# A change to a kernel

A Trainium2 kernel in raw Bass. Each change is traced through the code before it is run; then its result is given, and at the end why.

## The inputs

The reference program's inputs, by name, type and shape:

~~~text
x: float32 [32, 64, 128]
ctx_1024: float32 [32, 1601, 128]
mask_BxS2_bk0: bool [32, 1601]
L0_xattn_ln_x_g: float32 [128]
L0_xattn_ln_x_b: float32 [128]
L0_xattn_ln_l_g: float32 [128]
L0_xattn_ln_l_b: float32 [128]
L0_xattn_Wq: float32 [128, 1024]
L0_xattn_Wkv: float32 [128, 2048]
L0_xattn_Wout: float32 [1024, 128]
L0_xattn_ln_o_g: float32 [128]
L0_xattn_ln_o_b: float32 [128]
L0_attn_Wq: float32 [128, 128]
L0_attn_bq: float32 [128]
L0_attn_Wk: float32 [128, 128]
L0_attn_bk: float32 [128]
L0_attn_Wv: float32 [128, 128]
L0_attn_bv: float32 [128]
L0_attn_Wo: float32 [128, 128]
L0_attn_bo: float32 [128]
L0_attn_slopes: float32 [16]
L0_ffn_clip_x: float32 [1]
L0_ffn_clip_down: float32 [1]
L0_ffn_w_gate: float32 [352, 128]
L0_ffn_w_up: float32 [352, 128]
L0_ffn_w_down: float32 [128, 352]
~~~

## The kernel

This version passes the check below. Parts that the changes do not touch are left out, as marked.

~~~python
from contextlib import ExitStack
import numpy as np
import concourse.bass as bass
from concourse import mybir
F32 = mybir.dt.float32
F16 = mybir.dt.float16
BF16 = mybir.dt.bfloat16
U8 = mybir.dt.uint8
I32 = mybir.dt.int32
ALU = mybir.AluOpType
ACT = mybir.ActivationFunctionType
AX = mybir.AxisListType
B, M, N, D, H, E = 32, 64, 1601, 128, 16, 64
HQ = H * M
PAIRS = B // 2
P = 128
HALF = HQ // 2
LAG = 2
RING = 4
SRING = 2
EPS = 1e-5
AH, AE = 16, 8
FF = 352
FC = [(0, 128), (128, 128), (256, 96)]
TOK = B * M
MAGIC = 12582912.0
QMAX = 127.0
NEG16, NEG32 = -60000.0, -1e30
LATE = dict(scales=4, round=[5, 6], awT=8, fwT=[9, 10], fwdT=11, wdrow=12)
class Plan:
    def __init__(self, first, at):
        self.FIRST, self.KEYS = first, N - first
        self.FULL = self.KEYS // P
        self.TAIL = self.KEYS - self.FULL * P
        self.CH = self.FULL + 1
        self.TILES = self.CH + 1
        self.PAIRED = self.TAIL <= 64
        self.CTX_DMAS = 3 if self.PAIRED else 2
        self.LAT = 1 if self.PAIRED else 2
        self.steps = []
        for tile in range(self.TILES):
            self.steps += [(tile, None)] if self.PAIRED and tile < 2 else [(tile, 0), (tile, 1)]
        self.STEPS = len(self.steps)
        self.GROUPS = -(-self.CH // 4)
        self.PARTS = self.KEYS // 512 + 1
        self.JOB_T, self.JOB_Q = 0, self.GROUPS
        self.JOB_MAX = self.JOB_Q + 4
        self.JOB_MT = self.JOB_MAX + 8 * self.PARTS
        self.JOBS = self.JOB_MT + 1
        self.at = at
        self.POOL_LO = [t for t in range(self.STEPS) if t not in at["DVE_LO"]]
    def rows(self, t):
        tile, half = self.steps[t]
        return P if half is None or tile > 1 else (M, self.TAIL)[tile]
    def chunk(self, tile):
        return self.CH - 1 if tile == 1 else tile - 2
    def jobs_at(self, t):
        steps = self.at["T"] + self.at["Q"] + self.at["MAX"] + [self.at["MT"]]
        return [j for j, step in enumerate(steps) if step == t]
WHOLE = Plan(0, dict(
    STATS={14: (0, 5), 15: (5, 9), 16: (9, 13)}, AGGR=17, RSTD=18, XHAT=20, MASK=21,
    T=[0.5, 1.5, 2.5, 3.5], Q=[4.5, 5.5, 6.5, 7.5], XT=8, XLO={9: (0, 3), 10: (3, 6), 11: (6, 9), 12: (9, 11), 13: (11, 13)},
    MAX=[11 + m // 3 + 0.5 * (m % 3 > 0) for m in range(32)], MT=23,
    DVE_LO=[4, 5, 6, 7], RDEN=8, UN=12,
    PROJ=[14, 15, 16, 17], M0=19, P0=19, X1=21, M1=22, P1=23, XH=24, XHT=25, XHT_OUT=26, QKV=27, QKV_OUT=28,
    VBLK=29, KEXP=[30, 31], SC=[34, 36], ALIBI=[35, 37], SHIFT=38, EXP=40, PT=[41, 43], PT_OUT=[42, 44],
    PV=45, CX=47, CXT=48, CXT_OUT=49, WO=50, X2=51, P2=51, XF=53))
WINDOW = Plan(N - 448, dict(
    STATS={2: (0, 4)}, AGGR=2, RSTD=3, XHAT=6, MASK=6,
    T=[0], Q=[0, 1, 1, 1.5], XT=2, XLO={3: (0, 4)}, MAX=[2, 2.5, 3, 3.5, 4, 4.5, 4.5, 5], MT=5.5,
    DVE_LO=[], RDEN=3, UN=6,
    PROJ=[7, 8], M0=9, P0=9, X1=10, M1=10, P1=11, XH=13, XHT=14, XHT_OUT=14, QKV=15, QKV_OUT=15,
    VBLK=16, KEXP=[16, 17], SC=[18, 21], ALIBI=[18, 22], SHIFT=22, EXP=23, PT=[24, 25], PT_OUT=[24, 25],
    PV=26, CX=27, CXT=28, CXT_OUT=28, WO=29, X2=30, P2=30, XF=31))
def program(nc, x, ctx, mask, lnx_g, lnx_b, lnl_g, lnl_b, wq, wkv, wout, lno_g, lno_b,
            a_wq, a_bq, a_wk, a_bk, a_wv, a_bv, a_wo, a_bo, slopes, clip_x, clip_d, w_gate, w_up, w_down, out):
    es = ExitStack()
    with es:
        sb = lambda name, shape, dt: es.enter_context(nc.sbuf_tensor(name, shape, dt))
        def happened(value):
            return not isinstance(value, int) or value > 0
        s_a_hi = es.enter_context(nc.semaphore("a_hi"))
        s_amax_ready = es.enter_context(nc.semaphore("amax_ready"))
        s_consts = es.enter_context(nc.semaphore("consts"))
        s_ctx_moments = es.enter_context(nc.semaphore("ctx_moments"))
        s_ctx_rstd = es.enter_context(nc.semaphore("ctx_rstd"))
        s_ctx_ve = es.enter_context(nc.semaphore("ctx_ve"))
        s_cxT_ready = es.enter_context(nc.semaphore("cxT_ready"))
        s_cx_ready = es.enter_context(nc.semaphore("cx_ready"))
        s_den_loaded = es.enter_context(nc.semaphore("den_loaded"))
        s_den_stored = es.enter_context(nc.semaphore("den_stored"))
        s_diag_ready = es.enter_context(nc.semaphore("diag_ready"))
        s_down_made = es.enter_context(nc.semaphore("down_made"))
        s_dsum_ready = es.enter_context(nc.semaphore("dsum_ready"))
        s_den_col = es.enter_context(nc.semaphore("den_col"))
        s_lnT_loaded = es.enter_context(nc.semaphore("lnT_loaded"))
        s_early_max = es.enter_context(nc.semaphore("early_max"))
        s_early_top = es.enter_context(nc.semaphore("early_top"))
        s_early_ready = es.enter_context(nc.semaphore("early_ready"))
        s_dve_link = es.enter_context(nc.semaphore("dve_link"))
        s_ff_jobs = es.enter_context(nc.semaphore("ff_jobs"))
        s_fwq_ready = es.enter_context(nc.semaphore("fwq_ready"))
        s_gate_made = es.enter_context(nc.semaphore("gate_made"))
        s_h_ready = es.enter_context(nc.semaphore("h_ready"))
        s_h_rounded = es.enter_context(nc.semaphore("h_rounded"))
        s_hmax_row = es.enter_context(nc.semaphore("hmax_row"))
        s_hmax_one = es.enter_context(nc.semaphore("hmax_one"))
        s_hgmax_ready = es.enter_context(nc.semaphore("hgmax_ready"))
        s_hmax_ready = es.enter_context(nc.semaphore("hmax_ready"))
        s_hq_ready = es.enter_context(nc.semaphore("hq_ready"))
        s_hscale_ready = es.enter_context(nc.semaphore("hscale_ready"))
        s_ident = es.enter_context(nc.semaphore("ident"))
        s_ident_cast = es.enter_context(nc.semaphore("ident_cast"))
        s_in_aw = es.enter_context(nc.semaphore("in_aw"))
        s_in_fw = es.enter_context(nc.semaphore("in_fw"))
        s_in_lat = es.enter_context(nc.semaphore("in_lat"))
        s_in_small = es.enter_context(nc.semaphore("in_small"))
        s_in_wq = es.enter_context(nc.semaphore("in_wq"))
        s_in_wkv = es.enter_context(nc.semaphore("in_wkv"))
        s_in_wout = es.enter_context(nc.semaphore("in_wout"))
        s_in_rows = es.enter_context(nc.semaphore("in_rows"))
        s_maps_ready = es.enter_context(nc.semaphore("maps_ready"))
        s_late_made = es.enter_context(nc.semaphore("late_made"))
        s_late_act = es.enter_context(nc.semaphore("late_act"))
        s_late_dve = es.enter_context(nc.semaphore("late_dve"))
        s_jobs_made = es.enter_context(nc.semaphore("jobs_made"))
        s_jobs_taken = es.enter_context(nc.semaphore("jobs_taken"))
        s_kexp_ready = es.enter_context(nc.semaphore("kexp_ready"))
        s_lat_loaded = [es.enter_context(nc.semaphore(f"lat_loaded{k}")) for k in range(2)]
        s_lat_moments = es.enter_context(nc.semaphore("lat_moments"))
        s_lat_rstd = es.enter_context(nc.semaphore("lat_rstd"))
        s_lat_stored = es.enter_context(nc.semaphore("lat_stored"))
        s_lat_ve = es.enter_context(nc.semaphore("lat_ve"))
        s_lhat_ready = es.enter_context(nc.semaphore("lhat_ready"))
        s_lnT_ready = es.enter_context(nc.semaphore("lnT_ready"))
        s_lt_ready = es.enter_context(nc.semaphore("lt_ready"))
        s_mask32_ready = es.enter_context(nc.semaphore("mask32_ready"))
        s_mask_col = es.enter_context(nc.semaphore("mask_col"))
        s_maskbias_ready = es.enter_context(nc.semaphore("maskbias_ready"))
        s_negm_ready = es.enter_context(nc.semaphore("negm_ready"))
        s_out_stored = es.enter_context(nc.semaphore("out_stored"))
        s_pT_ready = es.enter_context(nc.semaphore("pT_ready"))
        s_pair_done = es.enter_context(nc.semaphore("pair_done"))
        s_moments_a = es.enter_context(nc.semaphore("moments_a"))
        s_moments_b = es.enter_context(nc.semaphore("moments_b"))
        s_rstd_a = es.enter_context(nc.semaphore("rstd_a"))
        s_rstd_b = es.enter_context(nc.semaphore("rstd_b"))
        s_ve_a = es.enter_context(nc.semaphore("ve_a"))
        s_ve_b = es.enter_context(nc.semaphore("ve_b"))
        s_pool_c = es.enter_context(nc.semaphore("pool_c"))
        s_probs_hi_ready = es.enter_context(nc.semaphore("probs_hi_ready"))
        s_probs_lo_dve = es.enter_context(nc.semaphore("probs_lo_dve"))
        s_probs_lo_pool = es.enter_context(nc.semaphore("probs_lo_pool"))
        s_probs_ready = es.enter_context(nc.semaphore("probs_ready"))
        s_qk_hi = es.enter_context(nc.semaphore("qk_hi"))
        s_qk_ready = es.enter_context(nc.semaphore("qk_ready"))
        s_raw_zero = es.enter_context(nc.semaphore("raw_zero"))
        s_rden_ready = es.enter_context(nc.semaphore("rden_ready"))
        s_scores_ready = es.enter_context(nc.semaphore("scores_ready"))
        s_sden_ready = es.enter_context(nc.semaphore("sden_ready"))
        s_attn_a = es.enter_context(nc.semaphore("attn_a"))
        s_attn_b = es.enter_context(nc.semaphore("attn_b"))
        s_self_scores = es.enter_context(nc.semaphore("self_scores"))
        s_setup_act = es.enter_context(nc.semaphore("setup_act"))
        s_setup_dve = es.enter_context(nc.semaphore("setup_dve"))
        s_setup_made = es.enter_context(nc.semaphore("setup_made"))
        s_sgu_ready = es.enter_context(nc.semaphore("sgu_ready"))
        s_shift_loaded = es.enter_context(nc.semaphore("shift_loaded"))
        s_sig_e = es.enter_context(nc.semaphore("sig_e"))
        s_silu_ready = es.enter_context(nc.semaphore("silu_ready"))
        s_smax_ready = es.enter_context(nc.semaphore("smax_ready"))
        s_sprobs_ready = es.enter_context(nc.semaphore("sprobs_ready"))
        s_x1_link = es.enter_context(nc.semaphore("x1_link"))
        s_xf_ready = es.enter_context(nc.semaphore("xf_ready"))
        s_tsc_shifted = es.enter_context(nc.semaphore("tsc_shifted"))
        s_uc_copied = es.enter_context(nc.semaphore("uc_copied"))
        s_ul_copied = es.enter_context(nc.semaphore("ul_copied"))
        s_un_ready = es.enter_context(nc.semaphore("un_ready"))
        s_up_made = es.enter_context(nc.semaphore("up_made"))
        s_values_done = es.enter_context(nc.semaphore("values_done"))
        s_vblk_ready = es.enter_context(nc.semaphore("vblk_ready"))
        s_x1_ready = es.enter_context(nc.semaphore("x1_ready"))
        s_x2_ready = es.enter_context(nc.semaphore("x2_ready"))
        s_x_loaded = es.enter_context(nc.semaphore("x_loaded"))
        s_xhT_ready = es.enter_context(nc.semaphore("xhT_ready"))
        s_xh_ready = es.enter_context(nc.semaphore("xh_ready"))
        s_xhat_ready = es.enter_context(nc.semaphore("xhat_ready"))
        s_xmax_row = es.enter_context(nc.semaphore("xmax_row"))
        s_xmax_one = es.enter_context(nc.semaphore("xmax_one"))
        s_xmax_ready = es.enter_context(nc.semaphore("xmax_ready"))
        s_xqT_ready = es.enter_context(nc.semaphore("xqT_ready"))
        s_xq_ready = es.enter_context(nc.semaphore("xq_ready"))
        s_xt_hi_ready = es.enter_context(nc.semaphore("xt_hi_ready"))
        s_xtT_hi = es.enter_context(nc.semaphore("xtT_hi"))
        s_xt_lo_ready = es.enter_context(nc.semaphore("xt_lo_ready"))
        s_y_ready = es.enter_context(nc.semaphore("y_ready"))
        s_ctx_loaded = [es.enter_context(nc.semaphore(f"ctx_loaded{k}")) for k in range(2)]
        lnT_dram = nc.dram_tensor("lnT_dram", [2, D, TOK], F16).ap()
        ltT_dram = nc.dram_tensor("ltT_dram", [2, D, TOK], F16).ap()
        lt_dram = nc.dram_tensor("lt_dram", [TOK, 2, D], F16).ap()
        den_dram = nc.dram_tensor("den_dram", [2, HQ], F32).ap()
        raw = sb("raw", [P, 2, WHOLE.CH, D], F32)
        xt_h = sb("xt_h", [P, 2, WHOLE.CH, D], F16)
        xt_l = sb("xt_l", [P, 2, WHOLE.CH, D], F16)
        xtT_h = sb("xtT_h", [P, 2, WHOLE.CH * P], F16)
        xtT_l = sb("xtT_l", [P, 2, WHOLE.CH * P], F16)
        qkc_h = sb("qkc_h", [P, 2, HQ], F16)
        qkc_l = sb("qkc_l", [P, 2, HQ], F16)
        qkl_h = sb("qkl_h", [P, HQ], F16)
        qkl_l = sb("qkl_l", [P, HQ], F16)
        mrow = sb("mrow", [1, HQ], F16)
        mT = sb("mT", [8, P], F16)
        mx = sb("mx", [P, 8, 4], F32)
        negm = sb("negm", [P, 8], F32)
        maskbias = sb("maskbias", [P, 2, WHOLE.CH], F32)
        p32 = sb("p32", [P, RING, HALF], F32)
        p_h = sb("p_h", [P, RING, HALF], F16)
        p_l = sb("p_l", [P, RING, HALF], F16)
        lnT = sb("lnT", [P, 2, M], F16)
        ltT = sb("ltT", [P, 2, 2, M], F16)
        lt = sb("lt", [P, 2, 2, D], F16)
        st = sb("st", [P, WHOLE.CH, 6], F32)
        mv = sb("mv", [P, WHOLE.CH, 2], F32)
        ve = sb("ve", [P, WHOLE.CH], F32)
        rstd = sb("rstd", [P, WHOLE.CH], F32)
        a_h = sb("a_h", [P, 2, H, D], F16)
        a_l = sb("a_l", [P, 2, H, D], F16)
        b_w = sb("b_w", [P, 2, H, D], F32)
        arena = sb("arena", [P, 14336], F32)
        x2_all = sb("x2_all", [P, PAIRS, D], F32)
        xf_all = sb("xf_all", [P, PAIRS, D], F32)
        amax = sb("amax", [P, PAIRS], F32)
        xpair = sb("xpair", [P, D], F32)
        def words(at, *shape):
            n = int(np.prod(shape))
            v = arena[:, at:at + n]
            if len(shape) == 2:
                v = v.rearrange("p (a b) -> p a b", a=shape[0])
            if len(shape) == 3:
                v = v.rearrange("p (a b c) -> p a b c", a=shape[0], b=shape[1])
            return v
        wq_sb, wkv_sb = words(0, 1024), words(1024, 2048)
        wqT = words(3072, 8, D)
        wkF = [words(4096, 8, D), words(5120, 8, D)]
        wvF = [words(6144, 8, D), words(7168, 8, D)]
        fold_map = words(8192, 4, D)
        wout_sb = words(10240, 8, D)
        lat = words(11264, PAIRS, D)
        lt_hi = words(13312, 1024).bitcast(F16).rearrange("p (a b) -> p a b", a=PAIRS)
        lt_lo = words(8704, 1024).bitcast(F16).rearrange("p (a b) -> p a b", a=PAIRS)
        lnT32 = words(0, 1024).rearrange("p (a b) -> p a b", a=2)
        mask32 = p32[0:B, :, :].rearrange("p a b -> p (a b)")[:, 0:N + M]
        mask8 = qkl_l[:, :].bitcast(U8)[0:B, 0:N]
        fw = words(10240, 768).rearrange("p (g c n) -> p g c n", g=2, c=3)
        aw = words(11008, 4, D)
        fwd = words(11520, FF)
        diag = words(11872, D)
        lnT_all = x2_all[:, :, :].rearrange("p a b -> p (a b)").bitcast(F16).rearrange("p (a b) -> p a b", a=2)
        ltT_all = xf_all[:, :, :].rearrange("p a b -> p (a b)").bitcast(F16).rearrange("p (a b) -> p a b", a=2)
        u_c = words(0, HQ)
        u_l = words(1024, 2, HQ)
        rdenb = words(4096, HQ)
        un = words(6144, 2, H, 2 * M)
        kexp = words(10240, 2, AH, M)
        tsc = words(12288, AH, M)
        pT = words(13312, 8, P)
        hT = words(0, 3, TOK)
        xq32 = words(6144, 2048)
        hq = words(8192, 3072).bitcast(BF16).rearrange("p (a b) -> p a b", a=3)
        xq = words(11264, 1024).bitcast(BF16).rearrange("p (a b) -> p a b", a=PAIRS)
        xqT = words(12288, 1024).bitcast(BF16)
        sil = words(13312, 2, 512)
        yout = raw[:, :, :, :].rearrange("p a c d -> p (a c d)")[:, 0:2048].rearrange("p (a b) -> p a b", a=4)
# ... lines 274 to 327 left out
        bank = [es.enter_context(nc.psum_tensor(f"bank{k}", [P, 512], F32)) for k in range(8)]
        ubank, sbank, jbank, abank = bank[0:2], bank[2:4], bank[4:6], bank[6:8]
        SETUP = ([("wq", 0), ("wq", 1), ("early", 0)] + [("wk", k) for k in range(4)] + [("A", k) for k in range(8)]
                 + [("wv", k) for k in range(4)] + [("B", k) for k in range(8)]
                 + [("lnT", k) for k in range(4)] + [("mask", WINDOW), ("mask", WHOLE)] + [("ltT", k) for k in range(4)])
        LAST = {"wq": "act", "wk": "act", "wv": "act", "B": "act", "ltT": "act",
                "early": "dve", "A": "dve", "mask": "dve", "lnT": "dve"}
        def setup_done(kind, k):
            q = SETUP.index((kind, k))
            who = LAST[kind]
            return {"act": s_setup_act, "dve": s_setup_dve}[who], sum(LAST[j] == who for j, _ in SETUP[:q + 1])
        def setup_bank(kind, k):
            return bank[SETUP.index((kind, k)) % 8]
        def setup_made(kind, k):
            return SETUP.index((kind, k)) + 1
        def head_of(hg, c):
            return 2 * (4 * (hg // 2) + c) + hg % 2
        def heads_of(t, k):
            cl, hg = divmod(k, 4)
            return t[:, cl, 8 * (hg // 2) + hg % 2:8 * (hg // 2) + 8:2, :]
        by_head = lambda bk: bk[:, :].rearrange("p (h d) -> p h d", h=4)
        SETUP_ACT = sum(LAST[j] == "act" for j, _ in SETUP)
        SETUP_DVE = sum(LAST[j] == "dve" for j, _ in SETUP)
        def rest_done(plan, b, t, back):
            t -= back
            if t < 0:
                b, t = b - 1, t + plan.STEPS
            if t in plan.at["DVE_LO"]:
                return s_probs_lo_dve, b * len(plan.at["DVE_LO"]) + plan.at["DVE_LO"].index(t) + 1
            return s_probs_lo_pool, b * len(plan.POOL_LO) + plan.POOL_LO.index(t) + 1
        def slot_of(plan, k, t):
            return (k * plan.STEPS + t) % RING
        def background(plan, i, since, s, tail):
            for back in range(2):
                if since > back:
                    tail(plan, i - 1 - back, s + back * 2 * plan.STEPS)
        def drain_pairs(plan, tail):
            for s in range(4 * plan.STEPS):
                if s < 2 * plan.STEPS:
                    tail(plan, PAIRS - 1, s)
                    tail(plan, PAIRS - 2, s + 2 * plan.STEPS)
                else:
                    tail(plan, PAIRS - 1, s)
# ... lines 371 to 373 left out
            def load_ctx(plan, b, par):
                mid = plan.FIRST + plan.FULL * P
                sp.dma_start(raw[:, par, 0:plan.FULL, :], ctx[bass.ds(b, 1), plan.FIRST:mid, :].rearrange("o (p c) d -> (o p) c d", c=plan.FULL)).then_inc(s_ctx_loaded[par], 16)
                for half in range(2 if plan.PAIRED else 1):
                    sp.dma_start(raw[M * half:M * half + plan.TAIL, par, plan.FULL, :], ctx[bass.ds(b, 1), mid:N, :].rearrange("o p d -> (o p) d")).then_inc(s_ctx_loaded[par], 16)
            def load_queries(n):
                sp.dma_start(lnT[:, :, :], lnT_dram[:, :, bass.ds(n * M, M)].rearrange("s d q -> d s q")).then_inc(s_lnT_loaded, 16)
            def load_latents(n, par):
                cols_of = bass.ds(n * M, M)
                sp.dma_start(ltT[:, par, :, :], ltT_dram[:, :, cols_of].rearrange("s d q -> d s q")).then_inc(s_lat_loaded[par], 16)
                for half in range(2):
                    sp.dma_start(lt[M * half:M * half + M, par, :, :], lt_dram[cols_of, :, :]).then_inc(s_lat_loaded[par], 16)
            def load_rows(plan, n, par):
                sp.wait_ge(s_jobs_made, n * plan.JOBS + plan.JOB_MT)
                sp.dma_start(xtT_h[127:128, par, 0:plan.CH * P], onesrow[:, 0:plan.CH * P]).then_inc(s_shift_loaded, 16)
                sp.wait_ge(s_jobs_taken, n * plan.JOBS + plan.JOBS)
                sp.dma_start(mrow[0:1, :], mT[:, :]).then_inc(s_shift_loaded, 16)
                sp.dma_start(qkc_h[127:128, par, :], mT[:, :]).then_inc(s_shift_loaded, 16)
            def den_rows(b, par):
                sp.wait_ge(s_ul_copied, 2 * b + 2)
                sp.wait_ge(s_uc_copied, 2 * b + 2)
                if happened(b):
                    sp.wait_ge(s_rden_ready, b)
                sp.dma_start(dcol[:, 0, :], u_c[127:128, :]).then_inc(s_den_col, 16)
                sp.dma_start(dcol[:, 1, :], u_l[127:128, par, :]).then_inc(s_den_col, 16)
            def rden_rows(b, par):
                sp.wait_ge(s_rden_ready, b + 1)
                sp.dma_start(den_dram[par, :].rearrange("(p c) -> p c", p=P), rcol[:, :]).then_inc(s_den_stored, 16)
                sp.wait_ge(s_den_stored, 16 * b + 16)
                if happened(b):
                    sp.wait_ge(s_un_ready, b)
                sp.dma_start(rdenb, den_dram[par, :].partition_broadcast(P)).then_inc(s_den_loaded, 16)
            def load_x(p):
                if happened(p):
                    sp.wait_ge(s_x1_ready, p)
                sp.dma_start(xpair[:, :], x[bass.ds(p * 2, 2), :, :].rearrange("b q d -> (b q) d")).then_inc(s_x_loaded, 16)
# ... lines 410 to 489 left out
        def _(pool):
# ... lines 491 to 526 left out
            def ahead(plan, n, par, t):
                at, CH = plan.at, plan.CH
                if t == at["RSTD"]:
                    pool.wait_ge(s_ctx_moments, n + 1)
                    g.tensor_tensor(ve[:, 0:CH], mv[:, 0:CH, 1], epsrow[:, 0:CH], ALU.add).then_inc(s_ctx_ve, 1)
                    pool.wait_ge(s_ctx_ve, n + 1)
                    g.tensor_tensor(rstd[:, 0:CH], ve[:, 0:CH], nhalf[:, 0:CH], ALU.pow).then_inc(s_ctx_rstd, 1)
                if t == at["MASK"]:
                    pool.wait_ge(s_xhat_ready, n + 1)
                    g.tensor_copy(raw[:, par, 0:CH, 127:128], mask_row[plan][:, bass.ds(n, 1), :].rearrange("p o c -> p c o")).then_inc(s_mask_col, 1)
            def prep(plan, n, par, t):
                at, CH = plan.at, plan.CH
                if t == at["XT"]:
                    g.tensor_copy(maskbias[:, par, 0:CH], mask_bias[plan][:, bass.ds(n, 1), :].rearrange("p o c -> p (o c)")).then_inc(s_maskbias_ready, 1)
                if t in at["XLO"]:
                    c0, c1 = at["XLO"][t]
                    pool.wait_ge(s_xt_hi_ready, n + 1)
                    op = g.tensor_tensor(xt_l[:, par, c0:c1, 0:127], raw[:, par, c0:c1, 0:127], xt_h[:, par, c0:c1, 0:127], ALU.subtract)
                    if c1 == CH:
                        op.then_inc(s_xt_lo_ready, 1)
            def rest(plan, i, k, t):
                if t in plan.at["DVE_LO"]:
                    return
                gg, r, slot = (i * 2 + k) * plan.STEPS + t, plan.rows(t), slot_of(plan, k, t)
                pool.wait_ge(s_probs_hi_ready, gg + 1)
                g.tensor_tensor(p_l[0:r, slot, :], p32[0:r, slot, :], p_h[0:r, slot, :], ALU.subtract).then_inc(s_probs_lo_pool, 1)
            def tail(plan, p, s):
                at = plan.at
                if s in (at["P0"], at["P1"]):
# ... lines 556 to 559 left out
                    g.tensor_tensor(srs[:, r:r + 1], sve[:, r:r + 1], nhalf[:, 0:1], ALU.pow).then_inc(s_rstd_a, 1)
                if s in at["KEXP"]:
                    k = at["KEXP"].index(s)
                    pool.wait_ge(s_qk_ready, p + 1)
                    if happened(2 * p):
                        pool.wait_ge(s_self_scores, 2 * p)
                    g.tensor_tensor(kexp[:, k, :, :], kT[:, k * M:k * M + M].unsqueeze(1).to_broadcast([P, AH, M]),
                                    blockmask[:, :].unsqueeze(2).to_broadcast([P, AH, M]), ALU.mult).then_inc(s_kexp_ready, 1)
                if s == at["SHIFT"]:
                    pool.wait_ge(s_smax_ready, p + 1)
                    g.tensor_tensor(tsc[:, :, :], tsc[:, :, :], smax[:, :].unsqueeze(2).to_broadcast([P, AH, M]), ALU.subtract).then_inc(s_tsc_shifted, 1)
# ... lines 571 to 581 left out
                def body(i, since, last):
                    for s in range(2 * plan.STEPS):
                        k, t = divmod(s, plan.STEPS)
                        rest(plan, i, k, t)
                        if not (last and k == 1):
                            prep(plan, i * 2 + k + 1, 1 - k, t)
                        if not last:
                            ahead(plan, i * 2 + k + 2, k, t)
                        background(plan, i, since, s, tail)
# ... lines 591 to 602 left out
        def _(act):
# ... lines 604 to 630 left out
            def late_weights(s):
                if s == 1:
                    act.wait_ge(s_in_rows, 9 * 16)
                    a.activation(sig[:, :], clip_row[:, :], ACT.Exp, scale=-1.0).then_inc(s_sig_e, 1)
                if s == LATE["awT"]:
                    act.wait_ge(s_late_made, 1)
                    a.activation(awT[:, :, :].rearrange("p k d -> p (k d)"), abank[0][:, :], ACT.Copy).then_inc(s_late_act, 1)
# ... lines 638 to 655 left out
            def probs(plan, i, k, t):
                b = i * 2 + k
                gg, tile, r, slot = b * plan.STEPS + t, plan.steps[t][0], plan.rows(t), slot_of(plan, k, t)
                act.wait_ge(s_scores_ready, gg + 1)
                formed, count = rest_done(plan, b, t, RING)
                if happened(count):
                    act.wait_ge(formed, count)
                if t == plan.LAT:
                    act.wait_ge(s_maskbias_ready, b + 1)
                bias = zrow[0:r, :] if tile == 0 else maskbias[0:r, k, plan.chunk(tile):plan.chunk(tile) + 1]
                a.activation(p32[0:r, slot, :], sbank[t % SRING][0:r, :], ACT.Exp, bias=bias).then_inc(s_probs_ready, 1)
            def heads(plan, i, k, t):
                gg, r, slot = (i * 2 + k) * plan.STEPS + t, plan.rows(t), slot_of(plan, k, t)
                act.wait_ge(s_probs_ready, gg + 1)
                if happened(gg - RING + 1):
                    act.wait_ge(s_values_done, gg - RING + 1)
                a.activation(p_h[0:r, slot, :], p32[0:r, slot, :], ACT.Copy).then_inc(s_probs_hi_ready, 1)
            def copy_context_part(plan, b, h):
                act.wait_ge(s_values_done, b * plan.STEPS + plan.STEPS - 1 + h)
                if happened(b):
                    act.wait_ge(s_un_ready, b)
                a.activation(u_c[:, HALF * h:HALF * h + HALF], ubank[h][:, :], ACT.Copy).then_inc(s_uc_copied, 1)
            def copy_latents_part(plan, b, k, h):
                act.wait_ge(s_values_done, b * plan.STEPS + min(h + 1, plan.LAT))
                if happened(b - 1):
                    act.wait_ge(s_un_ready, b - 1)
                a.activation(u_l[:, k, HALF * h:HALF * h + HALF], ubank[h][:, :], ACT.Copy).then_inc(s_ul_copied, 1)
            def tail(plan, p, s):
# ... lines 684 to 687 left out
                if s == at["QKV_OUT"]:
# ... lines 689 to 692 left out
                    a.activation(kT[:, :], abank[0][:, P:2 * P], ACT.Identity, bias=cols["bk"][:, :]).then_inc(s_qk_ready, 1)
                if s == at["EXP"]:
                    act.wait_ge(s_tsc_shifted, p + 1)
                    flat = tsc[:, :, :].rearrange("p h k -> p (h k)")
                    a.activation(flat, flat, ACT.Exp).then_inc(s_sprobs_ready, 1)
                if s in at["PT_OUT"]:
                    m = at["PT_OUT"].index(s)
                    act.wait_ge(s_attn_b, p * 7 + 3 + m)
                    a.activation(pT[:, 4 * m:4 * m + 4, :].rearrange("p h q -> p (h q)"), abank[1][:, :], ACT.Copy).then_inc(s_pT_ready, 1)
# ... lines 702 to 760 left out
        def _(pe):
# ... lines 762 to 874 left out
            def prep(plan, n, par, t):
                for j in plan.jobs_at(t):
                    job(plan, n, par, j)
# ... lines 878 to 926 left out
            def tail(plan, p, s):
# ... lines 928 to 943 left out
                if s == at["QKV"]:
# ... lines 945 to 950 left out
                    op.then_inc(s_attn_a, 1)
                if s in at["SC"]:
                    hf = at["SC"].index(s)
                    pe.wait_ge(s_kexp_ready, 2 * p + 2)
                    if hf == 0 and happened(p):
# ... lines 956 to 961 left out
                    op.then_inc(s_attn_b, 1)
                if s in at["PT"]:
                    m = at["PT"].index(s)
                    pe.wait_ge(s_sprobs_ready, p + 1)
                    if m == 1:
# ... lines 967 to 1053 left out
        def _(dve):
            v = nc.vector
            def link(op):
                link.count += 1
                op.then_inc(s_dve_link, 1)
                dve.wait_ge(s_dve_link, link.count)
            link.count = 0
            dve.wait_ge(s_in_lat, 16)
            def lat_moments():
                for c in range(PAIRS):
                    op = v.bn_stats(sst[:, c, :], lat[:, c, :])
                link(op)
                for c in range(PAIRS):
                    op = v.bn_aggr(smv[:, c, :], sst[:, c, :])
                op.then_inc(s_lat_moments, 1)
            def lat_centred():
                for c in range(PAIRS):
                    op = v.tensor_scalar(lat[:, c, :], lat[:, c, :], smv[:, c, 0:1], srs[:, c:c + 1], ALU.subtract, ALU.mult)
                return op
# ... lines 1073 to 1125 left out
            def round8(dst, src, inv, rws, tmp):
                link(v.tensor_scalar(tmp, src, inv, MAGIC, ALU.mult, ALU.add))
                link(v.tensor_scalar(tmp, tmp, MAGIC, QMAX, ALU.subtract, ALU.min))
                return v.tensor_scalar(dst, tmp, -QMAX - 1.0, None, ALU.max)
# ... lines 1130 to 1169 left out
            def ahead(plan, n, par, t):
                at, CH = plan.at, plan.CH
                if t in at["STATS"]:
                    if t == min(at["STATS"]):
                        dve.wait_ge(s_ctx_loaded[par], ctx_count(plan, n, par))
                        if happened(n):
                            dve.wait_ge(s_ctx_rstd, n)
                    for c in range(*at["STATS"][t]):
                        v.bn_stats(st[:, c, :], raw[:, par, c, :])
                if t == at["AGGR"]:
                    dve.drain()
                    for c in range(CH):
                        op = v.bn_aggr(mv[:, c, :], st[:, c, :])
                    op.then_inc(s_ctx_moments, 1)
                if t == at["XHAT"]:
                    dve.wait_ge(s_ctx_rstd, n + 1)
                    for c in range(CH):
# ... lines 1187 to 1222 left out
            def ctx_count(plan, n, par):
                return (n - par) * 8 * plan.CTX_DMAS + 16 * plan.CTX_DMAS
            def rest(plan, i, k, t):
                if t in plan.at["DVE_LO"]:
                    gg, r, slot = (i * 2 + k) * plan.STEPS + t, plan.rows(t), slot_of(plan, k, t)
                    dve.wait_ge(s_probs_hi_ready, gg + 1)
                    v.tensor_tensor(p_l[0:r, slot, :], p32[0:r, slot, :], p_h[0:r, slot, :], ALU.subtract).then_inc(s_probs_lo_dve, 1)
# ... lines 1230 to 1245 left out
            def moments(src, r):
                v.bn_stats(sst[:, r, :], src)
                dve.drain()
                return v.bn_aggr(smv[:, r, :], sst[:, r, :])
            def centred(dst, src, r):
                return v.tensor_scalar(dst, src, smv[:, r, 0:1], srs[:, r:r + 1], ALU.subtract, ALU.mult)
            def tail(plan, p, s):
# ... lines 1253 to 1269 left out
                if s == at["XH"]:
                    dve.wait_ge(s_rstd_a, p * 2 + 2)
                    centred(xh[:, :], x1[:, :], 1).then_inc(s_xh_ready, 1)
                if s == at["VBLK"]:
                    v.tensor_tensor(x1b[:, :], x1[:, :], rows["abo"][:, :], ALU.add)
                    dve.wait_ge(s_qk_ready, p + 1)
# ... lines 1276 to 1281 left out
                    op.then_inc(s_vblk_ready, 1)
                if s in at["ALIBI"]:
                    hf = at["ALIBI"].index(s)
                    dve.wait_ge(s_attn_b, p * 7 + 1 + hf)
                    v.scalar_tensor_tensor(tsc[:, 8 * hf:8 * hf + 8, :], abank[1][:, :].rearrange("p (h k) -> p h k", k=M), AE ** -0.5,
# ... lines 1287 to 1392 left out
_INS = ["x", "ctx_1024", "mask_BxS2_bk0", "L0_xattn_ln_x_g", "L0_xattn_ln_x_b", "L0_xattn_ln_l_g", "L0_xattn_ln_l_b",
# ... lines 1394 to 1396 left out
def kernel(**inputs):
    import concourse.bacc as bacc
    from concourse.bass_utils import run_bass_kernel_spmd
    nc = bacc.Bacc("TRN2", target_bir_lowering=False, num_devices=1)
    arrays, args = {}, []
    for name in _INS:
        a = np.ascontiguousarray(inputs[name])
        arrays[f"in_{name}"] = a
        args.append(nc.dram_tensor(f"in_{name}", a.shape, mybir.dt.from_np(a.dtype), kind="ExternalInput").ap())
    out = nc.dram_tensor("out", (B, M, D), F32, kind="ExternalOutput").ap()
    program(nc, *args, out)
    return run_bass_kernel_spmd(nc, [arrays], core_ids=[0]).results[0]["out"]
~~~

## The check

Each version is built for the chip and then run in the instruction-level simulator with its race detector on. The run must end, and the outputs must be finite and agree with the reference within bounds. A version can fail by a data race, a semaphore race, a deadlock, NaN or inf, wrong values, a read of memory that it has not written, or a refusal by the build. The simulator fills memory that was never written with NaN and refuses most reads of bytes that still belong to an earlier tile.

## Change 1, to the kernel above

~~~diff
--- before.py
+++ after.py
@@ -70,7 +70,7 @@
     T=[0], Q=[0, 1, 1, 1.5], XT=2, XLO={3: (0, 4)}, MAX=[2, 2.5, 3, 3.5, 4, 4.5, 4.5, 5], MT=5.5,
     DVE_LO=[], RDEN=3, UN=6,
     PROJ=[7, 8], M0=9, P0=9, X1=10, M1=10, P1=11, XH=13, XHT=14, XHT_OUT=14, QKV=15, QKV_OUT=15,
-    VBLK=16, KEXP=[16, 17], SC=[18, 21], ALIBI=[18, 22], SHIFT=22, EXP=23, PT=[24, 25], PT_OUT=[24, 25],
+    VBLK=16, KEXP=[16, 16], SC=[17, 21], ALIBI=[18, 22], SHIFT=22, EXP=23, PT=[24, 25], PT_OUT=[24, 25],
     PV=26, CX=27, CXT=28, CXT_OUT=28, WO=29, X2=30, P2=30, XF=31))
 def program(nc, x, ctx, mask, lnx_g, lnx_b, lnl_g, lnl_b, wq, wkv, wout, lno_g, lno_b,
             a_wq, a_bq, a_wk, a_bk, a_wv, a_bv, a_wo, a_bo, slopes, clip_x, clip_d, w_gate, w_up, w_down, out):
~~~

### Trace

1. One hunk, in `WINDOW`'s schedule table: `KEXP=[16, 17]` becomes `KEXP=[16, 16]`, and `SC=[18, 21]` becomes `SC=[17, 21]`. `WHOLE` is not altered. Touched through these names: Pool's writes of `kexp[:, 0]` and `kexp[:, 1]`, semaphore `s_kexp_ready`, PE's self-attention score matmuls, which wait on it, and their bank, which `ALIBI` reads as `abank[1]`. No shape or allocation changes.

2. Window geometry. KEYS = 448, FULL = 3, TAIL = 64, CH = 4, TILES = 5, PAIRED is true. `steps` has 1 + 1 + 2·3 = 8 entries, so STEPS = 8 and a body has 16 sub-steps. `background` calls `tail(plan, i - 1 - back, s + back * 2 * plan.STEPS)`: in body i, sub-step s runs tail s of pair i-1, then tail s+16 of pair i-2. Tail steps 16 and 17 of pair 0 therefore fall in body 2, sub-steps 0 and 1.

3. The earlier score step: does SC at 17 come ahead of its producers in program order? KEXP sits at 16, on Pool, and the wait `pe.wait_ge(s_kexp_ready, 2 * p + 2)` guards it. Moving PE to 17 is only a matter of position, provided the count reaches 2p+2 from instructions that can all execute without PE passing that wait. That is the question for the next steps.

4. The duplicated entry on Pool. The lines are `if s in at["KEXP"]:` and `k = at["KEXP"].index(s)`. Formerly s = 16 gave k = 0 and s = 17 gave k = 1, two multiplies and two increments per pair. Now at s = 16 the membership test holds once, and `index(16)` on `[16, 16]` returns the first position, 0. At s = 17 the test is false. The body contains a single `g.tensor_tensor(kexp[:, k, :, :], ...)` with `.then_inc(s_kexp_ready, 1)` and no loop over k. So each pair yields one increment, and `kexp[:, 1]` is not written by this code in the window plan.

5. Does some other line supply the second increment? The printed code increments `s_kexp_ready` only there. Part of `tail` on each engine is left out, but the passing version already had two increments per pair from this block, matching 2p+2 exactly: pair 0 needs 2, pair 1 needs 4, pair 15 needs 32. With one each the counts are 1, 2, 16. The target disagrees from pair 0 on.

6. Could pair 1's increment release pair 0's wait late? PE in body 2, sub-step 1 waits for 2 while the value is 1. Pool's next KEXP is pair 1's, in body 3, sub-step 0. It first takes `pool.wait_ge(s_qk_ready, p + 1)`, that is 2, then `pool.wait_ge(s_self_scores, 2 * p)`, also 2. The first comes from ACT's `kT` activation at `QKV_OUT`, s = 15, reading `abank[0]` after PE's QKV at s = 15. For pair 1 that PE work is in body 2, sub-step 15, behind the stalled sub-step 1 on the same instruction stream. ACT's own wait lines there are left out; the second wait is enough to look at as well: `s_self_scores` of 2 stands, by its name and role, for both score groups of pair 0 having consumed `kexp`, and the first of those is the stalled one. The cycle is PE on Pool's second increment, Pool on PE's pair-0 scores.

7. Other places. ALIBI at 18 and 22 still follows SC at 17 and 21, and `dve.wait_ge(s_attn_b, p * 7 + 1 + hf)` keeps its count, since SC still has two distinct entries. PT stays at 24 and 25 after EXP at 23. The `abank` order at SC 17 depends on left-out lines of `tail`. Were PE to pass, `kexp[:, 1]` would be whatever the arena holds there; the stall comes first.

8. Does the window plan run at all? The setup makes masks for both `WINDOW` and `WHOLE`; the line choosing between them is left out. If the check's inputs took only the whole plan, the changed table would be idle. That is the one way out.

9. Weighing: on any schedule where the window plan executes, PE waits at pair 0 for a count of 2 that stops at 1, and the producer of the next increment waits for PE. The stall precedes any use of the unwritten half of `kexp`. The forecast is a hang.

Verdict before the run: it deadlocks (chance of passing: 5 in 100).

### Result

The version deadlocked.

~~~text
DeadlockException: Deadlock detected!
simulate(): machine quiescent with 7 timeline(s) still parked — deadlock:
  Core 0: PE waits for PL, PL waits for ACT, ACT waits for PE.
  The program has branches, so an instruction said to be still to come may never run.
  Core 0: PE is stuck at I-6229 (EventSemaphore, just before kernel.py:960): kexp_ready (Sem146) is 1 and must be >= 2. PL I-916 (TensorTensor, kernel.py:566) adds 1 on each pass of its loop, and PL is stuck in that loop at I-924; 11 more instructions would add to it.
  Core 0: PL is stuck at I-924 (TensorTensor, kernel.py:552): probs_hi_ready (Sem170) is 34 and must be >= 35. ACT I-2273 (Activation, kernel.py:672) adds 1 on each pass of its loop, and ACT is stuck in that loop at I-2325; 255 more instructions would add to it.
  Core 0: ACT is stuck at I-2325 (EventSemaphore, just before kernel.py:666): scores_ready (Sem178) is 34 and must be >= 35. PE I-6075 (Matmult, kernel.py:903) adds 1 on each pass of its loop, and PE is stuck in that loop at I-6229; 255 more instructions would add to it.
  Core 0: DVE is stuck at I-12297 (TensorReduce, kernel.py:1210): jobs_made (Sem144) is 75 and must be >= 76. PE I-6087 (Matmult, kernel.py:848) adds 1 on each pass of its loop, and PE is stuck in that loop at I-6229; 369 more instructions would add to it.
  Core 0: SP is stuck at I-14735 (FusedRegOps, just before kernel.py:383): values_done (Sem199) is 32 and must be >= 33. PE I-6127 (Matmult, kernel.py:925) adds 1 on each pass of its loop, and PE is stuck in that loop at I-6229; 257 more instructions would add to it.
~~~

## Trying a fix

Step 4 found it: `kexp_ready` is 1 and must be >= 2. Step 6 misplaced Pool's stop: Pool is past KEXP, awaiting `probs_hi_ready` 35 at 34; ACT awaits `scores_ready` 35 from PE. Pool must do every k listed at s; other printed `.index(s)` lists hold distinct steps.

~~~diff
--- before.py
+++ after.py
@@ -559,6 +559,7 @@
                     pool.wait_ge(s_ve_a, p * 2 + r + 1)
                     g.tensor_tensor(srs[:, r:r + 1], sve[:, r:r + 1], nhalf[:, 0:1], ALU.pow).then_inc(s_rstd_a, 1)
-                if s in at["KEXP"]:
-                    k = at["KEXP"].index(s)
+                for k in range(2):
+                    if at["KEXP"][k] != s:
+                        continue
                     pool.wait_ge(s_qk_ready, p + 1)
                     if happened(2 * p):
~~~

At s = 16 of `WINDOW`, k = 0 and k = 1 now both run, so each pair gives two increments and 2p+2 is reached; Pool already got beyond sub-step 0 in the failing run. `WHOLE` keeps one per step. The second multiply moves one step earlier under the waits the first already takes. The remaining risk is the score bank at SC 17, whose guarding lines are left out; no printed window step between 17 and 18 uses it. Chance of passing: 93 in 100.

The patched version passed the check.

The run confirms that the loop over both entries cures the fault and leaves both moves of the change in place: KEXP twice at 16, the first score group at 17. The left-out guards of the score bank held there in the simulator; the patched version was not run on a chip. The patch gives up no part of the change. `SC`, `ALIBI`, `PT` and `PT_OUT` keep the single lookup, safe while their entries differ.

## Why change 1 failed

The deciding rule comes from the code: a wait for 2p+2 needs two increments per pair, while one membership test with `index(s)` gives one for each distinct step in the list. Before the change the distinct entries 16 and 17 protected these lines. A chip would stall too: the cycle of waits in the message does not depend on timing, and the printed code holds no other line that increments `s_kexp_ready`; that was not run.

The trace in hindsight. The forecast was right, and steps 4 and 5 decided it.

Step 6 is false in "Pool on PE's pair-0 scores": Pool does not get as far as pair 1's KEXP. It stops earlier, in `rest`, behind ACT, which waits for PE's next scores. The step also leaned on the name of `s_self_scores`, whose increments are in left-out lines.

Step 8's doubt is settled: the wait that failed stands at the window plan's sub-step 1 of body 2, so that plan ran. The unwritten `kexp[:, 1]` that steps 4 and 7 name is absent from the patched version, which writes both halves at step 16. That half shares arena words with `lat`, `aw` and `fwd`; the lines that load them are left out.

To carry over. When a schedule list is indexed by `list.index(s)` under a single membership test, check that its entries are distinct, and compare the number of increments per pair with the count that the consumer waits for.
